# A change to a kernel

A Trainium2 kernel in Tile for eight cores. Each change is traced through the code before it is run; then its result is given, and at the end why.

## The inputs

From the reference program:

~~~python
kernel_name = 'mk_adaln_ffn_d1_seqx_r2_a36507'
~~~

The reference program's inputs, by name, type and shape, before any split over the cores:

~~~text
x: bfloat16 [4, 1024, 1024]
fside_BxSxS_0: bfloat16 [4, 1024, 1024]
cond_512: bfloat16 [4, 256]
L0_cond_w: bfloat16 [1024]
L0_cond_u: bfloat16 [1024]
L0_ffn_weight: bfloat16 [1024, 1024]
L0_ffn_bias: bfloat16 [1024]
~~~

## The kernel

This version passes the check below.

~~~python
from concourse import mybir, bass
from concourse.libnrt import PhysicalAddress, logical_to_physical_core_id, get_dma_mask_from_physical
from concourse.masks import make_identity
AF = mybir.ActivationFunctionType
OP = mybir.AluOpType
AX = mybir.AxisListType
ET = mybir.EngineType
BF = mybir.dt.bfloat16
F32 = mybir.dt.float32
CORES = ("core_a", "core_b", "hbm")
NB = 4
def input_shard_spec():
    return {
        "x": (None, CORES, None),
        "fside_BxSxS_0": (None, None, CORES),
        "L0_cond_w": (CORES,),
        "L0_cond_u": (CORES,),
        "L0_ffn_weight": (CORES, None),
    }
def kernel(tc, ins, outs):
    nc = tc.nc
    V, S, G, T, SP = nc.vector, nc.scalar, nc.gpsimd, nc.tensor, nc.sync
    x, kv, cond = ins["x"], ins["fside_BxSxS_0"], ins["cond_512"]
    w, u = ins["L0_cond_w"], ins["L0_cond_u"]
    wt, bias = ins["L0_ffn_weight"], ins["L0_ffn_bias"]
    out = outs[0]
    groups = [list(range(8))]
    with (
        tc.sbuf_pool(name="const", bufs=1) as cp,
        tc.sbuf_pool(name="work", bufs=2) as wp,
        tc.psum_pool(name="ptr", bufs=1) as ptr,
        tc.psum_pool(name="pu", bufs=3) as pu,
        tc.psum_pool(name="pf", bufs=2) as pf,
        tc.psum_pool(name="po", bufs=2) as po,
    ):
        wall = cp.tile([128, 8, 1024], BF, name="wall")
        arecv = [cp.tile([128, 8, 128], BF, name=f"arecv{b}") for b in range(NB)]
        orecv = [cp.tile([128, 7, 1024], BF, name=f"orecv{b}") for b in range(NB)]
        kload = [cp.tile([128, 8, 128], BF, name=f"kload{b}") for b in range(NB)]
        xrow = [cp.tile([128, 1024], BF, name=f"xrow{b}") for b in range(NB)]
        wsb = cp.tile([128, 1024], BF, name="wsb")
        biasr = cp.tile([1, 1024], BF, name="biasr")
        condr = cp.tile([NB, 256], BF, name="condr")
        wu = cp.tile([128, 2], BF, name="wu")
        def load_k(b):
            SP.dma_start(out=kload[b][:], in_=kv[b].rearrange("(p j) c -> p j c", j=8))
        def load_x(b):
            SP.dma_start(out=xrow[b][:], in_=x[b])
        with tc.manual_schedule(engines={ET.SP}):
            load_k(0)
            SP.dma_start(out=wu[:, 0:1], in_=w[:].rearrange("(c o) -> c o", o=1))
            SP.dma_start(out=wu[:, 1:2], in_=u[:].rearrange("(c o) -> c o", o=1))
            SP.dma_start(out=condr[:], in_=cond[:, :])
            SP.dma_start(out=wsb[:], in_=wt[:, :])
            load_k(1)
            load_x(0)
            load_x(1)
            SP.dma_start(out=biasr[:], in_=bias[:].rearrange("(o f) -> o f", o=1))
            load_x(2)
            load_x(3)
            load_k(2)
            load_k(3)
        pid = nc.partition_id()
        ident = cp.tile([128, 128], BF, name="ident")
        make_identity(nc, ident[:])
        ones = cp.tile([NB, 128], F32, name="ones")
        onesb = cp.tile([1, 128], BF, name="onesb")
        sums = cp.tile([NB, 1], F32, name="sums")
        sdiag = cp.tile([NB, NB], F32, name="sdiag")
        tf = cp.tile([128, NB], F32, name="tf")
        dec = cp.tile([128, NB], F32, name="dec")
        dec2 = cp.tile([128, NB], F32, name="dec2")
        fac = cp.tile([128, NB], F32, name="fac")
        lnfac = cp.tile([128, NB], F32, name="lnfac")
        cap = cp.tile([128, NB], F32, name="cap")
        wuf = cp.tile([128, 3], F32, name="wuf")
        e1 = cp.tile([128, 1], F32, name="e1")
        tiny = cp.tile([128, 1], F32, name="tiny")
        diag = cp.tile([128, NB, 128], BF, name="diag")
        asum = cp.tile([128, 1], F32, name="asum")
        al2 = cp.tile([128, 1], F32, name="al2")
        sgn = cp.tile([128, 1024], BF, name="sgn")
        wdiag = cp.tile([128, 128], BF, name="wdiag")
        wmine = cp.tile([128, 1024], BF, name="wmine")
        biasb = cp.tile([128, 1024], BF, name="biasb")
        sig = [cp.tile([128, 8, 128], BF, name=f"sig{b}") for b in range(NB)]
        xb = [cp.tile([128, 1024], F32, name=f"xb{b}") for b in range(NB)]
        st = [dict() for _ in range(NB)]
        with (
            tc.collective(
                replica_groups=groups,
                shared_outs=[wall[:]] + [t[:] for t in arecv] + [t[:] for t in orecv],
                sems=1 + 2 * NB,
            ) as cc,
            tc.manual_schedule(engines={ET.Activation}),
        ):
            sw, sa, so = cc.sems[0], cc.sems[1 : 1 + NB], cc.sems[1 + NB :]
            def consts():
                V.memset(tiny[:], 1e-19)
                V.memset(ones[:], 1.0)
                V.memset(onesb[:], 1.0)
                V.tensor_copy(wuf[:, 0:2], wu[:])
                V.tensor_scalar(wuf[:, 2:3], wu[:, 1:2], -1.0, 30.0, OP.mult, OP.add)
                S.activation(e1[:], wuf[:, 0:1], AF.Exp)
                S.activation(e1[:], e1[:], AF.Exp, scale=-1.0)
                V.tensor_reduce(sums[:], condr[:], AX.X, OP.add)
                V.tensor_scalar(sdiag[:], ident[0:NB, 0:NB], sums[:, 0:1], None, OP.mult)
                pc = pu.tile([128, NB], F32, name="pc", tag="u")
                T.matmul(pc[:], ones[:], sdiag[:], start=True, stop=True)
                V.tensor_scalar(tf[:], pc[:], -1.0, 80.0, OP.mult, OP.min)
                S.activation(tf[:], tf[:], AF.Exp)
                V.tensor_scalar(tf[:], tf[:], 1.0, None, OP.add)
                V.reciprocal(tf[:], tf[:])
                V.tensor_scalar(dec[:], tf[:], 0.5, 0.5, OP.mult, OP.add)
                V.tensor_scalar(dec[:], dec[:], e1[:, 0:1], None, OP.mult)
                V.tensor_tensor(dec2[:], dec[:], dec[:], OP.mult)
                V.tensor_scalar(fac[:], tf[:], 0.2, 0.8, OP.mult, OP.add)
                V.tensor_scalar(cap[:], fac[:], 1e8, None, OP.mult)
                S.activation(lnfac[:], fac[:], AF.Ln)
                for b in range(NB):
                    V.tensor_scalar(diag[:, b, :], ident[:], dec[:, b : b + 1], None, OP.mult)
            def weights():
                V.tensor_reduce(asum[:], wsb[:], AX.X, OP.add, apply_absolute_value=True)
                V.tensor_scalar(al2[:], asum[:], 2.0 / 1024.0, None, OP.mult)
                V.tensor_scalar(sgn[:], wsb[:], 0.0, 0.5, OP.is_ge, OP.subtract)
                V.tensor_scalar(wdiag[:], ident[:], al2[:, 0:1], None, OP.mult)
                for h in range(2):
                    pw = pu.tile([128, 512], F32, name="pw", tag="u")
                    for i in range(4):
                        cb = h * 4 + i
                        T.matmul(pw[:, i * 128 : (i + 1) * 128], sgn[:, cb * 128 : (cb + 1) * 128], wdiag[:], start=True, stop=True)
                    S.activation(wmine[:, h * 512 : (h + 1) * 512], pw[:], AF.Copy)
                inc = cc.remote_dma_broadcast_einops(wall[:], wmine[:], remote_sem=sw, repeat="R p f -> S p R f")
                cc.wait_inc(sw, inc, acquire=[wall[:]])
            def bias_rows():
                for h in range(2):
                    pb = pu.tile([128, 512], F32, name="pb", tag="u")
                    T.matmul(pb[:], onesb[:], biasr[:, h * 512 : (h + 1) * 512], start=True, stop=True)
                    S.activation(biasb[:, h * 512 : (h + 1) * 512], pb[:], AF.Copy)
            def sigmoid(b):
                pt = ptr.tile([128, 8, 128], BF, name="pt")
                for j in range(8):
                    T.transpose(pt[:, j, :], xrow[b][:, j * 128 : (j + 1) * 128], ident[:])
                S.activation(sig[b][:], pt[:], AF.Sigmoid)
            def front(b):
                pt = ptr.tile([128, 2, 4, 128], BF, name="pt")
                for j in range(8):
                    T.transpose(pt[:, j % 2, j // 2, :], kload[b][:, j, :], ident[:])
                v = wp.tile([128, 2, 512], BF, name="v")
                S.activation(v[:].rearrange("c e (p j) -> c e j p", j=4), pt[:], AF.Copy)
                kc = wp.tile([128, 2, 512], BF, name="kc")
                V.tensor_scalar(kc[:], v[:], 30.0, None, OP.min)
                kc2 = wp.tile([128, 2, 512], F32, name="kc2")
                G.tensor_scalar(kc2[:], v[:], wuf[:, 2:3], -3.3e38, OP.min, OP.max)
                ek = wp.tile([128, 2, 512], BF, name="ek")
                S.activation(ek[:], kc[:], AF.Exp)
                ekv = wp.tile([128, 2, 512], BF, name="ekv")
                V.tensor_tensor(ekv[:], ek[:], v[:], OP.mult)
                euk = wp.tile([128, 2, 512], BF, name="euk")
                S.activation(euk[:], kc2[:], AF.Exp, bias=wuf[:, 1:2])
                eukv = wp.tile([128, 2, 512], BF, name="eukv")
                G.tensor_tensor(eukv[:], euk[:], v[:], OP.mult)
                st[b].update(d=ek, n=ekv, cd=euk, cn=eukv)
            def scan(b, nm, back):
                d, src = diag[:, b, :], st[b][nm]
                a2 = dec2[:, b : b + 1].broadcast_to([128, 512])
                up = pu.tile([128, 512], F32, name="up", tag="u")
                res = wp.tile([128, 512], BF, name=f"r{nm}{int(back)}")
                if not back:
                    T.matmul(up[:], ident[:], src[:, 0, :], start=True, stop=False)
                    T.matmul(up[:, 1:512], d, src[:, 1, 0:511], start=False, stop=True)
                    V.tensor_tensor_scan(res[:], a2, up[:], 0.0, OP.mult, OP.add)
                else:
                    T.matmul(up[:], ident[:], src[:, 1, :], start=True, stop=False)
                    T.matmul(up[:, 0:511], d, src[:, 0, 1:512], start=False, stop=True)
                    V.tensor_tensor_scan(res[:, ::-1], a2, up[:, ::-1], 0.0, OP.mult, OP.add)
                st[b][nm + str(int(back))] = res
            def combine(b, nm, e):
                d, ctr = diag[:, b, :], st[b]["c" + nm]
                fe, bo = st[b][nm + "0"], st[b][nm + "1"]
                ps = pf.tile([128, 512], F32, name="ps", tag="f")
                first, second = (fe, bo) if e == 0 else (bo, fe)
                T.matmul(ps[:], ident[:], ctr[:, e, :], start=True, stop=False)
                T.matmul(ps[:], ident[:], first[:], start=False, stop=False)
                T.matmul(ps[:], d, second[:], start=False, stop=True)
                return ps
            def fin_den(b):
                lns = []
                for e in range(2):
                    ps = combine(b, "d", e)
                    ln = wp.tile([128, 512], F32, name=f"ln{e}")
                    S.activation(ln[:], ps[:], AF.Ln, bias=tiny[:, 0:1])
                    lns.append(ln)
                rqs = []
                for e in range(2):
                    rq = wp.tile([128, 512], BF, name=f"rq{e}")
                    S.activation(rq[:], lns[e][:], AF.Exp, scale=-1.0, bias=lnfac[:, b : b + 1])
                    rqs.append(rq)
                st[b]["rq"] = rqs
            def fin_num(b):
                at = wp.tile([128, 8, 128], BF, name="at")
                atv = at[:].rearrange("c s q -> c (s q)").rearrange("c (m e) -> c e m", e=2)
                for e in range(2):
                    ps = combine(b, "n", e)
                    V.scalar_tensor_tensor(atv[:, e, :], st[b]["rq"][e][:], cap[:, b : b + 1], ps[:], OP.min, OP.mult)
                inc = cc.remote_dma_broadcast_einops(arecv[b][:], at[:], remote_sem=sa[b], rearrange="R p S q -> S p R q")
                cc.wait_inc(sa[b], inc, acquire=[arecv[b][:]])
            def ffn(b):
                G.tensor_tensor(xb[b][:], xrow[b][:], biasb[:], OP.add)
                am = wp.tile([128, 8, 128], BF, name="am")
                V.tensor_tensor(am[:], arecv[b][:], sig[b][:], OP.mult)
                ob = wp.tile([128, 1024], BF, name="ob")
                for h in range(2):
                    ps = po.tile([128, 512], F32, name="pout")
                    for r in range(8):
                        T.matmul(ps[:], am[:, r, :], wall[:, 4 * h : 4 * h + 4, r * 128 : (r + 1) * 128], start=r == 0, stop=r == 7)
                    V.tensor_tensor(ob[:, h * 512 : (h + 1) * 512], ps[:], xb[b][:, h * 512 : (h + 1) * 512], OP.add)
                for arm in tc.SwitchCoreId([ET.Pool], n=128):
                    rank = arm.logical % 8
                    base = arm.logical - rank
                    node = arm.node_id_4
                    if rank == 0:
                        n = 0
                        for k in range(1, 8):
                            src = logical_to_physical_core_id(base + k, node)
                            n += bin(get_dma_mask_from_physical(src, arm.pa.phys)).count("1")
                        cc.wait_entry_barrier(synchronizes=[])
                        cc.wait_inc(so[b], n, acquire=[orecv[b][:]])
                    else:
                        dst = PhysicalAddress.from_phys(logical_to_physical_core_id(base, node), node_id=node)
                        cc.remote_dma(
                            orecv[b][:, rank - 1, :],
                            ob[:],
                            remote_sem=so[b],
                            pid=dst.pnc,
                            routing_id=dst.rid,
                            dma_engine_mask=get_dma_mask_from_physical(arm.pa.phys, dst.phys),
                        )
                ov = out[b].rearrange("(r q) o -> q r o", q=128)
                with tc.If(pid == 0):
                    SP.dma_start(out=ov[:, 0, :], in_=ob[:])
                    SP.dma_start(out=ov[:, 1:8, :], in_=orecv[b][:])
            S.preload_act_table_set("natural_log_exp_and_others")
            consts()
            front(0)
            weights()
            front(1)
            scan(0, "d", 0)
            scan(0, "d", 1)
            scan(0, "n", 0)
            scan(0, "n", 1)
            bias_rows()
            for b in range(NB):
                sigmoid(b)
            S.preload_act_table_set("natural_log_exp_and_others")
            for b in range(NB):
                fin_den(b)
                if b + 2 < NB:
                    front(b + 2)
                fin_num(b)
                if b + 1 < NB:
                    scan(b + 1, "d", 0)
                    scan(b + 1, "d", 1)
                    scan(b + 1, "n", 0)
                    scan(b + 1, "n", 1)
                ffn(b)
~~~

## The check

Each version is built for the chip and then run in the instruction-level simulator with its race detector on. The run must end, and the outputs must be finite and agree with the reference within bounds. A version can fail by a data race, a semaphore race, a deadlock, NaN or inf, wrong values, a read of memory that it has not written, or a refusal by the build. The simulator fills memory that was never written with NaN and refuses most reads of bytes that still belong to an earlier tile. Tile gives a tile its slot at its first write; tiles of one tag take their slots in the order in which the code first writes them, while other ready work may be reordered; a deadlock over slots is found when the kernel is built.

## Change 1, to the kernel above

~~~diff
--- before.py
+++ after.py
@@ -9,6 +9,29 @@
 F32 = mybir.dt.float32
 CORES = ("core_a", "core_b", "hbm")
 NB = 4
+ORDER = """
+Ta0 c1 va0 Tb0 kca0 kcb0 cw cpe c2 eka0 cs ce vb0 ekva0 T1 cu
+c3 wred sl0 id0a0 wsg ekb0 c4 wd euk0 id0b0 sd0a0 wpe1 ekvb0 id10 wcp1 wpe0
+sd0b0 v1 in00 eukvo0 wcp0 sd10 c5 kc1 in10 xb10 wbc T2 sn00 ek1 cde0 eukve0
+ekm1 cdo0 euk1 v2 id01 sn10 lne0 ekv1 X0 lno0 X1 kc2 id11 rqe0 cne0 ek2
+sd01 eukvo1 cno0 sd11 rqo0 in01 eukve1 in11 nme0 tabS nmo0 xb12 cde1 a2a0 sig0 cdo1
+sn01 X2 xb01 sig1 id02 sn11 X3 sl2 xb02 g00 id12 g10 sig2 xb00 f0a0 sd02
+f0b0 sig3 ekv2 f1a0 o00 tabE f1b0 snd00 lne1 sd12 cne1 rqe1 o10 xb11 lno1 in02
+snd10 in12 nme1 euk2 cno1 eukve2 T3 sn02 rqo1 cde2 nmo1 v3 a2a1 sn12 lne2 cdo2
+rqe2 eukvo2 kc3 lno2 cne2 g01 rqo2 cno2 nme2 ek3 nmo2 f0a1 g11 a2a2 id03 sl3
+f0b1 ekv3 f1a1 sd03 euk3 o01 id13 in03 snd01 f1b1 sd13 eukve3 in13 o11 cde3 g02
+sn03 cdo3 g12 lne3 lno3 f0a2 sn13 snd11 rqo3 f0b2 rqe3 eukvo3 cne3 o02 cno3 nme3
+snd02 f1a2 nmo3 a2a3 f1b2 xb03 o12 g03 g13 snd12 f0a3 xb13 f0b3 o03 f1a3 snd03
+f1b3 o13 snd13
+""".split()
+GATE = 'VGGV'
+WCOPY = 'S'
+EKV_POOL = '123'
+EUK = 'dass'
+C4 = 'G'
+WRED = 'S'
+WSG = 'V'
+E30 = 10686474581524.463
 def input_shard_spec():
     return {
         "x": (None, CORES, None),
@@ -28,193 +51,282 @@
     with (
         tc.sbuf_pool(name="const", bufs=1) as cp,
         tc.sbuf_pool(name="work", bufs=2) as wp,
-        tc.psum_pool(name="ptr", bufs=1) as ptr,
-        tc.psum_pool(name="pu", bufs=3) as pu,
+        tc.psum_pool(name="ptr", bufs=2) as ptr,
+        tc.psum_pool(name="pu", bufs=2) as pu,
         tc.psum_pool(name="pf", bufs=2) as pf,
         tc.psum_pool(name="po", bufs=2) as po,
     ):
         wall = cp.tile([128, 8, 1024], BF, name="wall")
         arecv = [cp.tile([128, 8, 128], BF, name=f"arecv{b}") for b in range(NB)]
         orecv = [cp.tile([128, 7, 1024], BF, name=f"orecv{b}") for b in range(NB)]
-        kload = [cp.tile([128, 8, 128], BF, name=f"kload{b}") for b in range(NB)]
+        kload0 = [cp.tile([128, 4, 128], BF, name=f"kload0{h}") for h in range(2)]
+        kload = [None] + [cp.tile([128, 8, 128], BF, name=f"kload{b}") for b in range(1, NB)]
         xrow = [cp.tile([128, 1024], BF, name=f"xrow{b}") for b in range(NB)]
         wsb = cp.tile([128, 1024], BF, name="wsb")
-        biasr = cp.tile([1, 1024], BF, name="biasr")
         condr = cp.tile([NB, 256], BF, name="condr")
         wu = cp.tile([128, 2], BF, name="wu")
+        biasb = cp.tile([128, 1024], BF, name="biasb")
+        def load_k0(h):
+            SP.dma_start(out=kload0[h][:], in_=kv[0, h * 512 : (h + 1) * 512].rearrange("(p j) c -> p j c", j=4))
         def load_k(b):
             SP.dma_start(out=kload[b][:], in_=kv[b].rearrange("(p j) c -> p j c", j=8))
-        def load_x(b):
-            SP.dma_start(out=xrow[b][:], in_=x[b])
         with tc.manual_schedule(engines={ET.SP}):
-            load_k(0)
+            load_k0(0)
+            SP.dma_start(out=condr[:], in_=cond[:, :])
+            load_k0(1)
             SP.dma_start(out=wu[:, 0:1], in_=w[:].rearrange("(c o) -> c o", o=1))
             SP.dma_start(out=wu[:, 1:2], in_=u[:].rearrange("(c o) -> c o", o=1))
-            SP.dma_start(out=condr[:], in_=cond[:, :])
+            load_k(1)
             SP.dma_start(out=wsb[:], in_=wt[:, :])
-            load_k(1)
-            load_x(0)
-            load_x(1)
-            SP.dma_start(out=biasr[:], in_=bias[:].rearrange("(o f) -> o f", o=1))
-            load_x(2)
-            load_x(3)
+            for b in range(NB):
+                SP.dma_start(out=xrow[b][:], in_=x[b])
+            SP.dma_start(out=biasb[:], in_=bias[:].rearrange("(o f) -> o f", o=1).broadcast_to([128, 1024]))
             load_k(2)
             load_k(3)
-        pid = nc.partition_id()
+        pid = SP.partition_id()
         ident = cp.tile([128, 128], BF, name="ident")
         make_identity(nc, ident[:])
-        ones = cp.tile([NB, 128], F32, name="ones")
-        onesb = cp.tile([1, 128], BF, name="onesb")
-        sums = cp.tile([NB, 1], F32, name="sums")
-        sdiag = cp.tile([NB, NB], F32, name="sdiag")
-        tf = cp.tile([128, NB], F32, name="tf")
-        dec = cp.tile([128, NB], F32, name="dec")
-        dec2 = cp.tile([128, NB], F32, name="dec2")
-        fac = cp.tile([128, NB], F32, name="fac")
-        lnfac = cp.tile([128, NB], F32, name="lnfac")
-        cap = cp.tile([128, NB], F32, name="cap")
-        wuf = cp.tile([128, 3], F32, name="wuf")
-        e1 = cp.tile([128, 1], F32, name="e1")
-        tiny = cp.tile([128, 1], F32, name="tiny")
+        def small(name, n=NB, p=128):
+            return cp.tile([p, n], F32, name=name)
+        ones, sums, sdiag = small("ones", 128, NB), small("sums", 1, NB), small("sdiag", NB, NB)
+        tf, dec, dec2, fac, lnfac, cap = (small(n) for n in ("tf", "dec", "dec2", "fac", "lnfac", "cap"))
+        slackb, uf, eu, kcap, e1, tiny, thirty, lnhalf, asum, al2 = (
+            small(n, 1) for n in ("slackb", "uf", "eu", "kcap", "e1", "tiny", "thirty", "lnhalf", "asum", "al2")
+        )
         diag = cp.tile([128, NB, 128], BF, name="diag")
-        asum = cp.tile([128, 1], F32, name="asum")
-        al2 = cp.tile([128, 1], F32, name="al2")
         sgn = cp.tile([128, 1024], BF, name="sgn")
         wdiag = cp.tile([128, 128], BF, name="wdiag")
         wmine = cp.tile([128, 1024], BF, name="wmine")
-        biasb = cp.tile([128, 1024], BF, name="biasb")
         sig = [cp.tile([128, 8, 128], BF, name=f"sig{b}") for b in range(NB)]
+        dummy = cp.tile([128, 512], BF, name="dummy")
         xb = [cp.tile([128, 1024], F32, name=f"xb{b}") for b in range(NB)]
         st = [dict() for _ in range(NB)]
+        g = {}
+        ops = {}
         with (
             tc.collective(
                 replica_groups=groups,
                 shared_outs=[wall[:]] + [t[:] for t in arecv] + [t[:] for t in orecv],
-                sems=1 + 2 * NB,
+                sems=1 + 3 * NB,
             ) as cc,
-            tc.manual_schedule(engines={ET.Activation}),
+            tc.manual_schedule(engines={ET.Activation, ET.PE, ET.DVE, ET.Pool, ET.SP}),
         ):
             sw, sa, so = cc.sems[0], cc.sems[1 : 1 + NB], cc.sems[1 + NB :]
-            def consts():
-                V.memset(tiny[:], 1e-19)
-                V.memset(ones[:], 1.0)
-                V.memset(onesb[:], 1.0)
-                V.tensor_copy(wuf[:, 0:2], wu[:])
-                V.tensor_scalar(wuf[:, 2:3], wu[:, 1:2], -1.0, 30.0, OP.mult, OP.add)
-                S.activation(e1[:], wuf[:, 0:1], AF.Exp)
-                S.activation(e1[:], e1[:], AF.Exp, scale=-1.0)
+            def warm(n):
+                ps = po.tile([128, 512], F32, name="pout")
+                for _ in range(n):
+                    T.matmul(ps[:], dummy[:, 0:128], dummy[:], start=True, stop=True)
+            def c1():
                 V.tensor_reduce(sums[:], condr[:], AX.X, OP.add)
                 V.tensor_scalar(sdiag[:], ident[0:NB, 0:NB], sums[:, 0:1], None, OP.mult)
-                pc = pu.tile([128, NB], F32, name="pc", tag="u")
-                T.matmul(pc[:], ones[:], sdiag[:], start=True, stop=True)
-                V.tensor_scalar(tf[:], pc[:], -1.0, 80.0, OP.mult, OP.min)
+            def cpe():
+                g["pc"] = pu.tile([128, NB], F32, name="pc", tag="u")
+                T.matmul(g["pc"][:], ones[:], sdiag[:], start=True, stop=True)
+            def cw():
+                S.activation(e1[:], wu[:, 0:1], AF.Exp)
+                S.activation(e1[:], e1[:], AF.Exp, scale=-1.0, bias=lnhalf[:, 0:1])
+            def c2():
+                V.tensor_scalar(tf[:], g["pc"][:], -1.0, 80.0, OP.mult, OP.min)
+            def ce():
                 S.activation(tf[:], tf[:], AF.Exp)
+            def c3():
                 V.tensor_scalar(tf[:], tf[:], 1.0, None, OP.add)
                 V.reciprocal(tf[:], tf[:])
-                V.tensor_scalar(dec[:], tf[:], 0.5, 0.5, OP.mult, OP.add)
-                V.tensor_scalar(dec[:], dec[:], e1[:, 0:1], None, OP.mult)
+                V.tensor_scalar(dec[:], tf[:], 1.0, e1[:, 0:1], OP.add, OP.mult)
+                V.tensor_scalar(diag[:, 0, :], ident[:], dec[:, 0:1], None, OP.mult)
                 V.tensor_tensor(dec2[:], dec[:], dec[:], OP.mult)
-                V.tensor_scalar(fac[:], tf[:], 0.2, 0.8, OP.mult, OP.add)
-                V.tensor_scalar(cap[:], fac[:], 1e8, None, OP.mult)
+            def cs():
+                V.tensor_copy(uf[:], wu[:, 1:2])
+                V.tensor_scalar(slackb[:], uf[:], -1.0, 30.0, OP.mult, OP.add)
+                V.tensor_scalar(kcap[:], slackb[:], 30.0, 88.0, OP.max, OP.min)
+            def cu():
+                S.activation(eu[:], uf[:], AF.Exp)
+            def c4():
+                eng = G if C4 == "G" else V
+                eng.tensor_scalar(fac[:], tf[:], 0.2, 0.8, OP.mult, OP.add)
+                eng.tensor_scalar(cap[:], fac[:], 1e8, None, OP.mult)
+                for b in range(1, NB):
+                    eng.tensor_scalar(diag[:, b, :], ident[:], dec[:, b : b + 1], None, OP.mult)
+            def c5():
                 S.activation(lnfac[:], fac[:], AF.Ln)
-                for b in range(NB):
-                    V.tensor_scalar(diag[:, b, :], ident[:], dec[:, b : b + 1], None, OP.mult)
-            def weights():
-                V.tensor_reduce(asum[:], wsb[:], AX.X, OP.add, apply_absolute_value=True)
+            def wred():
+                if WRED == "S":
+                    S.activation(wmine[:], wsb[:], AF.Abs, accum_out=asum[:, 0:1])
+                else:
+                    V.tensor_reduce(asum[:], wsb[:], AX.X, OP.add, apply_absolute_value=True)
+            def wsg():
+                (G if WSG == "G" else V).tensor_scalar(sgn[:], wsb[:], 0.0, 0.5, OP.is_ge, OP.subtract)
+            def wd():
                 V.tensor_scalar(al2[:], asum[:], 2.0 / 1024.0, None, OP.mult)
-                V.tensor_scalar(sgn[:], wsb[:], 0.0, 0.5, OP.is_ge, OP.subtract)
                 V.tensor_scalar(wdiag[:], ident[:], al2[:, 0:1], None, OP.mult)
-                for h in range(2):
-                    pw = pu.tile([128, 512], F32, name="pw", tag="u")
-                    for i in range(4):
-                        cb = h * 4 + i
-                        T.matmul(pw[:, i * 128 : (i + 1) * 128], sgn[:, cb * 128 : (cb + 1) * 128], wdiag[:], start=True, stop=True)
-                    S.activation(wmine[:, h * 512 : (h + 1) * 512], pw[:], AF.Copy)
+            def wpe(h):
+                g[h] = po.tile([128, 512], F32, name="pout")
+                for i in range(4):
+                    cb = h * 4 + i
+                    T.matmul(g[h][:, i * 128 : (i + 1) * 128], sgn[:, cb * 128 : (cb + 1) * 128], wdiag[:], start=True, stop=True)
+            def wcp(h):
+                cols = slice(h * 512, (h + 1) * 512)
+                if WCOPY == "S":
+                    S.activation(wmine[:, cols], g[h][:], AF.Copy)
+                else:
+                    V.tensor_copy(wmine[:, cols], g[h][:])
+            def wbc():
                 inc = cc.remote_dma_broadcast_einops(wall[:], wmine[:], remote_sem=sw, repeat="R p f -> S p R f")
                 cc.wait_inc(sw, inc, acquire=[wall[:]])
-            def bias_rows():
-                for h in range(2):
-                    pb = pu.tile([128, 512], F32, name="pb", tag="u")
-                    T.matmul(pb[:], onesb[:], biasr[:, h * 512 : (h + 1) * 512], start=True, stop=True)
-                    S.activation(biasb[:, h * 512 : (h + 1) * 512], pb[:], AF.Copy)
-            def sigmoid(b):
+            def sig_t(b):
                 pt = ptr.tile([128, 8, 128], BF, name="pt")
                 for j in range(8):
                     T.transpose(pt[:, j, :], xrow[b][:, j * 128 : (j + 1) * 128], ident[:])
-                S.activation(sig[b][:], pt[:], AF.Sigmoid)
-            def front(b):
+                st[b]["sigt"] = pt
+            def sigmoid(b):
+                S.activation(sig[b][:], st[b]["sigt"][:], AF.Sigmoid)
+            def tiles0():
+                st[0]["pt"] = ptr.tile([128, 2, 2, 2, 128], BF, name="pt")
+                for n, bufs in (("v", 3), ("kc", 2), ("E", 2), ("ekv", 2)):
+                    st[0][n] = wp.tile([128, 2, 512], BF, name=n, bufs=bufs)
+                st[0]["ek"] = st[0]["E"]
+            def half(n, h, split=False):
+                t = st[0][n][:, :, 256 * h : 256 * h + 256]
+                return t.rearrange("c e (p j) -> c e j p", j=2) if split else t
+            def t0(h):
+                if h == 0:
+                    tiles0()
+                for j in range(4):
+                    T.transpose(st[0]["pt"][:, h, j % 2, j // 2, :], kload0[h][:, j, :], ident[:])
+            def kc0(h):
+                V.tensor_scalar(half("kc", h, True), st[0]["pt"][:, h], 30.0, None, OP.min)
+            def v0(h):
+                S.activation(half("v", h, True), st[0]["pt"][:, h], AF.Copy)
+            def ek0(h):
+                S.activation(half("ek", h), half("kc", h), AF.Exp)
+            def ekv0(h):
+                V.tensor_tensor(half("ekv", h), half("ek", h), half("v", h), OP.mult)
+            def id00(h):
+                ek = st[0]["ek"]
+                if h == 0:
+                    st[0]["ud0"] = pu.tile([128, 512], F32, name="up", tag="u")
+                up = st[0]["ud0"]
+                T.matmul(up[:, 256 * h : 256 * h + 256], ident[:], ek[:, 0, 256 * h : 256 * h + 256], start=True, stop=False)
+                lo = 1 if h == 0 else 256
+                T.matmul(up[:, lo : 256 * h + 256], diag[:, 0, :], ek[:, 1, lo - 1 : 256 * h + 255], start=False, stop=True)
+            def sd00(h):
+                a2 = dec2[:, 0:1].broadcast_to([128, 256])
+                if h == 0:
+                    st[0]["rd0"] = wp.tile([128, 512], BF, name="rd0")
+                res = st[0]["rd0"]
+                cols = slice(256 * h, 256 * h + 256)
+                V.tensor_tensor_scan(
+                    res[:, cols], a2, st[0]["ud0"][:, cols], 0.0 if h == 0 else res[:, 255:256], OP.mult, OP.add
+                )
+            def front_t(b):
                 pt = ptr.tile([128, 2, 4, 128], BF, name="pt")
                 for j in range(8):
                     T.transpose(pt[:, j % 2, j // 2, :], kload[b][:, j, :], ident[:])
-                v = wp.tile([128, 2, 512], BF, name="v")
-                S.activation(v[:].rearrange("c e (p j) -> c e j p", j=4), pt[:], AF.Copy)
-                kc = wp.tile([128, 2, 512], BF, name="kc")
-                V.tensor_scalar(kc[:], v[:], 30.0, None, OP.min)
-                kc2 = wp.tile([128, 2, 512], F32, name="kc2")
-                G.tensor_scalar(kc2[:], v[:], wuf[:, 2:3], -3.3e38, OP.min, OP.max)
-                ek = wp.tile([128, 2, 512], BF, name="ek")
-                S.activation(ek[:], kc[:], AF.Exp)
-                ekv = wp.tile([128, 2, 512], BF, name="ekv")
-                V.tensor_tensor(ekv[:], ek[:], v[:], OP.mult)
-                euk = wp.tile([128, 2, 512], BF, name="euk")
-                S.activation(euk[:], kc2[:], AF.Exp, bias=wuf[:, 1:2])
-                eukv = wp.tile([128, 2, 512], BF, name="eukv")
-                G.tensor_tensor(eukv[:], euk[:], v[:], OP.mult)
-                st[b].update(d=ek, n=ekv, cd=euk, cn=eukv)
-            def scan(b, nm, back):
-                d, src = diag[:, b, :], st[b][nm]
-                a2 = dec2[:, b : b + 1].broadcast_to([128, 512])
+                st[b]["pt"] = pt
+            def front_v(b):
+                v = wp.tile([128, 2, 512], BF, name="v", bufs=3)
+                S.activation(v[:].rearrange("c e (p j) -> c e j p", j=4), st[b]["pt"][:], AF.Copy)
+                st[b]["v"] = v
+            def front_kc(b):
+                st[b]["kc"] = wp.tile([128, 2, 512], BF, name="kc")
+                V.tensor_scalar(st[b]["kc"][:], st[b]["v"][:], kcap[:, 0:1] if EUK[b] == "a" else 30.0, None, OP.min)
+            def front_ek(b):
+                st[b]["ek"] = st[b]["E"] = wp.tile([128, 2, 512], BF, name="E")
+                S.activation(st[b]["ek"][:], st[b]["kc"][:], AF.Exp)
+            def front_ekm(b):
+                st[b]["ek"] = wp.tile([128, 2, 512], BF, name="ekm")
+                V.tensor_scalar(st[b]["ek"][:], st[b]["E"][:], E30, None, OP.min)
+            def front_ekv(b):
+                st[b]["ekv"] = wp.tile([128, 2, 512], BF, name="ekv")
+                eng = G if str(b) in EKV_POOL else V
+                eng.tensor_tensor(st[b]["ekv"][:], st[b]["ek"][:], st[b]["v"][:], OP.mult)
+            def front_sl(b):
+                st[b]["sl"] = wp.tile([128, 2, 512], F32, name="slack")
+                if EUK[b] == "d":
+                    V.tensor_scalar(st[b]["sl"][:], st[b]["v"][:], uf[:, 0:1], 30.0, OP.add, OP.min)
+                else:
+                    S.activation(st[b]["sl"][:], st[b]["v"][:], AF.Relu, scale=-1.0, bias=slackb[:, 0:1])
+            def front_euk(b):
+                st[b]["euk"] = wp.tile([128, 2, 512], BF, name="euk")
+                if EUK[b] == "a":
+                    V.tensor_scalar(st[b]["euk"][:], st[b]["E"][:], eu[:, 0:1], E30, OP.mult, OP.min)
+                elif EUK[b] == "d":
+                    S.activation(st[b]["euk"][:], st[b]["sl"][:], AF.Exp)
+                else:
+                    S.activation(st[b]["euk"][:], st[b]["sl"][:], AF.Exp, scale=-1.0, bias=thirty[:, 0:1])
+            def front_eukv(b, e):
+                if "eukv" not in st[b]:
+                    st[b]["eukv"] = wp.tile([128, 2, 512], BF, name="eukv")
+                G.tensor_tensor(st[b]["eukv"][:, e, :], st[b]["euk"][:, e, :], st[b]["v"][:, e, :], OP.mult)
+            SRC = {"d": "ek", "n": "ekv"}
+            def inject(b, nm, back):
+                d, src = diag[:, b, :], st[b][SRC[nm]]
                 up = pu.tile([128, 512], F32, name="up", tag="u")
-                res = wp.tile([128, 512], BF, name=f"r{nm}{int(back)}")
                 if not back:
                     T.matmul(up[:], ident[:], src[:, 0, :], start=True, stop=False)
                     T.matmul(up[:, 1:512], d, src[:, 1, 0:511], start=False, stop=True)
-                    V.tensor_tensor_scan(res[:], a2, up[:], 0.0, OP.mult, OP.add)
                 else:
                     T.matmul(up[:], ident[:], src[:, 1, :], start=True, stop=False)
                     T.matmul(up[:, 0:511], d, src[:, 0, 1:512], start=False, stop=True)
+                st[b][f"u{nm}{back}"] = up
+            def scan(b, nm, back):
+                a2 = dec2[:, b : b + 1].broadcast_to([128, 512])
+                up = st[b][f"u{nm}{back}"]
+                res = wp.tile([128, 512], BF, name=f"r{nm}{back}")
+                if not back:
+                    V.tensor_tensor_scan(res[:], a2, up[:], 0.0, OP.mult, OP.add)
+                else:
                     V.tensor_tensor_scan(res[:, ::-1], a2, up[:, ::-1], 0.0, OP.mult, OP.add)
-                st[b][nm + str(int(back))] = res
+                st[b][f"r{nm}{back}"] = res
             def combine(b, nm, e):
-                d, ctr = diag[:, b, :], st[b]["c" + nm]
-                fe, bo = st[b][nm + "0"], st[b][nm + "1"]
+                d, ctr = diag[:, b, :], st[b]["euk" if nm == "d" else "eukv"]
+                fe, bo = st[b][f"r{nm}0"], st[b][f"r{nm}1"]
                 ps = pf.tile([128, 512], F32, name="ps", tag="f")
-                first, second = (fe, bo) if e == 0 else (bo, fe)
                 T.matmul(ps[:], ident[:], ctr[:, e, :], start=True, stop=False)
-                T.matmul(ps[:], ident[:], first[:], start=False, stop=False)
-                T.matmul(ps[:], d, second[:], start=False, stop=True)
-                return ps
-            def fin_den(b):
-                lns = []
-                for e in range(2):
-                    ps = combine(b, "d", e)
-                    ln = wp.tile([128, 512], F32, name=f"ln{e}")
-                    S.activation(ln[:], ps[:], AF.Ln, bias=tiny[:, 0:1])
-                    lns.append(ln)
-                rqs = []
-                for e in range(2):
-                    rq = wp.tile([128, 512], BF, name=f"rq{e}")
-                    S.activation(rq[:], lns[e][:], AF.Exp, scale=-1.0, bias=lnfac[:, b : b + 1])
-                    rqs.append(rq)
-                st[b]["rq"] = rqs
-            def fin_num(b):
-                at = wp.tile([128, 8, 128], BF, name="at")
-                atv = at[:].rearrange("c s q -> c (s q)").rearrange("c (m e) -> c e m", e=2)
-                for e in range(2):
-                    ps = combine(b, "n", e)
-                    V.scalar_tensor_tensor(atv[:, e, :], st[b]["rq"][e][:], cap[:, b : b + 1], ps[:], OP.min, OP.mult)
-                inc = cc.remote_dma_broadcast_einops(arecv[b][:], at[:], remote_sem=sa[b], rearrange="R p S q -> S p R q")
+                T.matmul(ps[:], d if e else ident[:], fe[:], start=False, stop=False)
+                T.matmul(ps[:], ident[:] if e else d, bo[:], start=False, stop=True)
+                st[b][f"c{nm}{e}"] = ps
+            def ln(b, e):
+                st[b][f"ln{e}"] = wp.tile([128, 512], F32, name=f"ln{e}")
+                S.activation(st[b][f"ln{e}"][:], st[b][f"cd{e}"][:], AF.Ln, bias=tiny[:, 0:1])
+            def rq(b, e):
+                st[b][f"rq{e}"] = wp.tile([128, 512], BF, name=f"rq{e}")
+                S.activation(st[b][f"rq{e}"][:], st[b][f"ln{e}"][:], AF.Exp, scale=-1.0, bias=lnfac[:, b : b + 1])
+            def num(b, e):
+                if "at" not in st[b]:
+                    st[b]["at"] = wp.tile([128, 8, 128], BF, name="at")
+                atv = st[b]["at"][:].rearrange("c s q -> c (s q)").rearrange("c (m e) -> c e m", e=2)
+                V.scalar_tensor_tensor(atv[:, e, :], st[b][f"rq{e}"][:], cap[:, b : b + 1], st[b][f"cn{e}"][:], OP.min, OP.mult)
+            def a2a(b):
+                inc = cc.remote_dma_broadcast_einops(arecv[b][:], st[b]["at"][:], remote_sem=sa[b], rearrange="R p S q -> S p R q")
                 cc.wait_inc(sa[b], inc, acquire=[arecv[b][:]])
-            def ffn(b):
-                G.tensor_tensor(xb[b][:], xrow[b][:], biasb[:], OP.add)
-                am = wp.tile([128, 8, 128], BF, name="am")
-                V.tensor_tensor(am[:], arecv[b][:], sig[b][:], OP.mult)
-                ob = wp.tile([128, 1024], BF, name="ob")
-                for h in range(2):
-                    ps = po.tile([128, 512], F32, name="pout")
-                    for r in range(8):
-                        T.matmul(ps[:], am[:, r, :], wall[:, 4 * h : 4 * h + 4, r * 128 : (r + 1) * 128], start=r == 0, stop=r == 7)
-                    V.tensor_tensor(ob[:, h * 512 : (h + 1) * 512], ps[:], xb[b][:, h * 512 : (h + 1) * 512], OP.add)
+            def xbias(b, h):
+                cols = slice(h * 512, (h + 1) * 512)
+                G.tensor_tensor(xb[b][:, cols], xrow[b][:, cols], biasb[:, cols], OP.add)
+            def gate(b, h):
+                if "am" not in st[b]:
+                    st[b]["am"] = wp.tile([128, 8, 128], BF, name="am")
+                blk = slice(4 * h, 4 * h + 4)
+                eng = V if GATE[b] == "V" else G
+                eng.tensor_tensor(st[b]["am"][:, blk, :], arecv[b][:, blk, :], sig[b][:, blk, :], OP.mult)
+            def ffn(b, h, part):
+                if part == 0:
+                    st[b][f"po{h}"] = po.tile([128, 512], F32, name="pout")
+                for r in range(4 * part, 4 * part + 4):
+                    T.matmul(
+                        st[b][f"po{h}"][:],
+                        st[b]["am"][:, r, :],
+                        wall[:, 4 * h : 4 * h + 4, r * 128 : (r + 1) * 128],
+                        start=r == 0,
+                        stop=r == 7,
+                    )
+            def ffn_out(b, h):
+                if "ob" not in st[b]:
+                    st[b]["ob"] = wp.tile([128, 1024], BF, name="ob")
+                cols = slice(h * 512, (h + 1) * 512)
+                V.tensor_tensor(st[b]["ob"][:, cols], st[b][f"po{h}"][:], xb[b][:, cols], OP.add)
+            def send(b, h):
+                sem, cols, ob = so[2 * b + h], slice(h * 512, (h + 1) * 512), st[b]["ob"]
                 for arm in tc.SwitchCoreId([ET.Pool], n=128):
                     rank = arm.logical % 8
                     base = arm.logical - rank
@@ -225,42 +337,56 @@
                             src = logical_to_physical_core_id(base + k, node)
                             n += bin(get_dma_mask_from_physical(src, arm.pa.phys)).count("1")
                         cc.wait_entry_barrier(synchronizes=[])
-                        cc.wait_inc(so[b], n, acquire=[orecv[b][:]])
+                        cc.wait_inc(sem, n, acquire=[orecv[b][:, :, cols]])
                     else:
                         dst = PhysicalAddress.from_phys(logical_to_physical_core_id(base, node), node_id=node)
                         cc.remote_dma(
-                            orecv[b][:, rank - 1, :],
-                            ob[:],
-                            remote_sem=so[b],
+                            orecv[b][:, rank - 1, cols],
+                            ob[:, cols],
+                            remote_sem=sem,
                             pid=dst.pnc,
                             routing_id=dst.rid,
                             dma_engine_mask=get_dma_mask_from_physical(arm.pa.phys, dst.phys),
                         )
                 ov = out[b].rearrange("(r q) o -> q r o", q=128)
                 with tc.If(pid == 0):
-                    SP.dma_start(out=ov[:, 0, :], in_=ob[:])
-                    SP.dma_start(out=ov[:, 1:8, :], in_=orecv[b][:])
+                    SP.dma_start(out=ov[:, 0, cols], in_=ob[:, cols])
+                    SP.dma_start(out=ov[:, 1:8, cols], in_=orecv[b][:, :, cols])
+            for f in (c1, cpe, cw, c2, ce, c3, cs, cu, c4, c5, wred, wsg, wd, wbc):
+                ops[f.__name__] = f
+            ops["tabS"] = lambda: S.preload_act_table_set("sigmoid_and_others")
+            ops["tabE"] = lambda: S.preload_act_table_set("natural_log_exp_and_others")
+            def add(name, f, *args):
+                ops[name] = lambda: f(*args)
+            for h in range(2):
+                add(f"wpe{h}", wpe, h)
+                add(f"wcp{h}", wcp, h)
+                for nm, f in (("T", t0), ("kc", kc0), ("v", v0), ("ek", ek0), ("ekv", ekv0), ("id0", id00), ("sd0", sd00)):
+                    add(f"{nm}{'ab'[h]}0", f, h)
+            for b in range(NB):
+                for nm, f in (
+                    ("T", front_t), ("v", front_v), ("kc", front_kc), ("ek", front_ek), ("ekv", front_ekv),
+                    ("ekm", front_ekm), ("sl", front_sl), ("euk", front_euk), ("X", sig_t), ("sig", sigmoid), ("a2a", a2a),
+                ):
+                    add(f"{nm}{b}", f, b)
+                for h in range(2):
+                    e = "eo"[h]
+                    for nm in "dn":
+                        add(f"i{nm}{h}{b}", inject, b, nm, h)
+                        add(f"s{nm}{h}{b}", scan, b, nm, h)
+                        add(f"c{nm}{e}{b}", combine, b, nm, h)
+                    for nm, f in (("eukv", front_eukv), ("ln", ln), ("rq", rq), ("nm", num)):
+                        add(f"{nm}{e}{b}", f, b, h)
+                    for nm, f in (("g", gate), ("xb", xbias), ("o", ffn_out), ("snd", send)):
+                        add(f"{nm}{h}{b}", f, b, h)
+                    add(f"f{h}a{b}", ffn, b, h, 0)
+                    add(f"f{h}b{b}", ffn, b, h, 1)
             S.preload_act_table_set("natural_log_exp_and_others")
-            consts()
-            front(0)
-            weights()
-            front(1)
-            scan(0, "d", 0)
-            scan(0, "d", 1)
-            scan(0, "n", 0)
-            scan(0, "n", 1)
-            bias_rows()
-            for b in range(NB):
-                sigmoid(b)
-            S.preload_act_table_set("natural_log_exp_and_others")
-            for b in range(NB):
-                fin_den(b)
-                if b + 2 < NB:
-                    front(b + 2)
-                fin_num(b)
-                if b + 1 < NB:
-                    scan(b + 1, "d", 0)
-                    scan(b + 1, "d", 1)
-                    scan(b + 1, "n", 0)
-                    scan(b + 1, "n", 1)
-                ffn(b)
+            V.memset(dummy[:], 0.0)
+            V.memset(lnhalf[:], -0.6931471805599453)
+            V.memset(tiny[:], 1e-19)
+            V.memset(thirty[:], 30.0)
+            V.memset(ones[:], 1.0)
+            warm(7)
+            for name in ORDER:
+                ops[name]()
~~~

### Trace

1. The diff in order.
 - Constants: `ORDER`, the engine selectors and `E30`.
 - Pools: `ptr` 1 to 2, `pu` 3 to 2.
 - Loads: batch 0's `kload` becomes two `kload0` halves; `biasr` goes and `biasb` is filled by a broadcast DMA; loads are reordered.
 - `pid` comes from SP.
 - Small tiles and `dummy` are new; `sems` becomes `1 + 3 * NB`; five engines are scheduled manually.
 - Constants and weights are split into small functions.
 - Batch 0's front and first scan run in halves; the `euk` forms vary by batch.
 - Gate, ffn, output and send run in halves, with semaphore `so[2 * b + h]`.
 - The calls run from `ORDER`.

2. Space. PSUM: `pt` is 8·128·2 = 2048 B, one bank, so the pools take 2+2+2+2 = 8 banks, all there are. SBUF const: wall 16384, arecv 8192, orecv 57344, kload 8192, xrow 8192, sig 8192, xb 16384, the 2048 B tiles wsb, biasb, sgn and wmine 8192, and ident, ones, diag, wdiag, dummy and condr 3584, plus under 1 KiB of small tiles: about 135300. Work: v 6144; kc, E, ekv, ekm, euk, eukv 24576; slack 8192; scan results 8192; ln 8192; rq 4096; at, am, ob 12288; sum 71680. The total is near 207000 against about 208 KiB (the Trainium skill, SBUF page: 224 KiB less 16 KiB). It fits by about 6 KB.

3. Layout of the halves. Row 512h+4p+j has parity j%2 and pair index 256h+2p+j//2. `pt[:, h, j % 2, j // 2, :]` is read as `c e j p`, and the target is `(p j)` with j=2 at column 256h+2p+j//2. They agree for h=0, p=0 (column 0) and for h=1, p=127, j=3 (column 511).

4. Do V and S collide on batch 0's `pt` bank? `va0` and `kca0` both read it while `Tb0` writes the other half. They are one tile, and Tile serializes same-bank pairs on two engines. Program order is Ta0, va0, Tb0, kca0, so the chain is acyclic.

5. Does `id0b0` spoil the first half? `id0a0` writes columns 0:256 with start, then adds at 1:256 from `ek[:, 1, 0:255]`, which closes that group. `id0b0` starts at 256:512, clearing the bank's bits but not its data (PSUM page), then adds 256:512 from `ek[:, 1, 255:511]`. No later matmul adds to columns 0:256. `sd0a0` reads intact sums.

6. The second half-scan starts from `res[:, 255:256]`, bf16, where the full scan carried its own state. `sd0a0` precedes `sd0b0`, and Tile tracks the read. The Trainium skill's VectorE page allows a [P,1] operand in its own dtype. One rounding of the carry is comparable to the rounding of the stored results.

7. Slots of `pu`: pc, ud0, id10, in00, in10, id01, id11, in01, in11, id02 and so on. Each needs the reader two back, earlier in `ORDER`. id10: c2 is earlier. in00: sd0a0 and sd0b0 are earlier. in10: sd10. id01: sn00. id11: sn10. in01: sd01. id02: sn01. in12: sd12. id03: sn02. in13: sd13 stands just before. Two slots suffice.

8. Slots of `ptr`: Ta0, T1, T2, X0, X1, X2, X3, T3. X0 follows v1, X1 follows v2, X2 follows sig0, X3 follows sig1, T3 follows sig2. `po`: warm, wpe1, wpe0, f0a0, f1a0, f0a1 onward. The warm tile has no reader, only matmuls; f0a0 follows wcp1, f1a0 follows wcp0, f0a1 follows o00, f1a2 follows o11, f1a3 follows o12. `pf`: cne0 follows lne0, cde1 follows nme0, cdo2 follows nmo1, cde3 follows nme2. No cycle.

9. SBUF slots. v has three: v3 follows eukve0. E: ek3 follows ekm1 and euk1. euk: euk2 follows cdo0 and euk3 follows cdo1. eukv: eukve2 follows cno0. am: g02 follows f1b0, g03 follows f1b1. ob: o02 follows snd10, o03 follows snd11. at: nme2 follows a2a0.

10. Is anything used before it is made? diag 0 comes from c3 before id0a0; diag 1..3 from c4 before id01; lnfac from c5 before rqe0; uf from cs before sl0 and cu; eu from cu before euk1; sgn and wdiag before wpe1; both wcp before wbc. sl2 precedes euk2 and sl3 precedes euk3. All eight xb pieces precede their `o` pieces. f0b1 follows g11. Every batch has its pieces in the list.

11. Arithmetic. `e1` now holds 0.5·exp(-exp(w)), so (tf+1)·e1 equals the old `dec`. Batch 0: exp(min(v+u, 30)). Batches 2 and 3: exp(30 − relu(30−u−v)), the same. Batch 1: E = exp(min(v, kcap)), with kcap between 30 and 88, stays finite in bf16; min with E30 gives the old ek, and E·e^u capped at E30 gives euk. The combine operands swap only order.

12. Operands. Pool takes SBUF only: c4, ekv, eukv, xbias and the gates all qualify. `wred` writes its elementwise result to `wmine`, which both wcp calls overwrite later on the same engine; the accumulator goes to fp32 `asum`. The scans and `num` have one PSUM tensor each. `biasb` repeats a DRAM source, which the DMA page allows. Relu is filler in every set, and between tabS and tabE ScalarE runs only sigmoid and Relu.

13. Send semaphores. 13 sems less 5 leave 8, indices 0 to 7; each half has its own, so no two sends share a count. Rank 0 acquires `orecv[b][:, :, cols]`, and each sender writes those columns of its own row. Could rank 0, held in snd00, starve peers? They need only wall and a2a0 to reach snd00, both issued earlier. The predicate uses an SP register and only SP DMAs sit under it; each store reads `ob` and `orecv` columns written before it.

14. Forecast: no fault found. The riskiest access is `sd0b0`'s bf16 initial value beside the shared bank; `sd0a0` earlier on V and the closed first group cover it. What remains is builder behaviour for `SP.partition_id()` and the bf16 start value. A pass is expected.

Verdict before the run: it passes the check (chance of passing: 82 in 100).

### Result

The version passed the check.

## Why change 1 passed

A near version read memory that it had not written, or went out of bounds:

~~~text
concourse.bass_interp.WorkerFailure: Worker process crashed during simulation: 1 (exit code 1), 2 (exit code 1), 3 (exit code 1), 4 (exit code 1), 5 (exit code 1), 6 (exit code 1), 7 (exit code 1), 8 (exit code 1)
Worker 1 raised RuntimeError: Attempt to read data for sbuf tensor slackb_167 (id: 38) accessed memory that's uninitialized
(The other workers' errors are in this exception's `raised`, and on stderr.)
~~~

From that version to this one (the hunks that bear on the fault; 4 others are left out):

~~~diff
--- before.py
+++ after.py
@@ -11,20 +11,26 @@
 NB = 4
 ORDER = """
-Ta0 c1 va0 Tb0 kca0 cw cpe kcb0 c2 eka0 vb0 ekva0 T1 ce sl0 c3
-id0a0 ekb0 wred id0b0 id10 euk0 c4 v1 wsg sl1 eukve0 ekvb0 wpe0 sd0a0 wpe1 wcp0
-xb01 kc1 T2 wcp1 sd0b0 ek1 X0 xb02 in00 wbc v2 sd10 in10 sn00 euk1 eukvo0
-X1 kc2 id01 ek2 xb03 ekv1 cde0 lne0 eukvo1 cdo0 sn10 lno0 sd01 id11 rqe0 eukve1
-cne0 rqo0 sd11 cno0 xb12 tabS in01 nme0 in11 xb00 nmo0 cde1 a2a0 sn01 sig0 cdo1
-X2 xb10 sig1 ekv2 id02 g00 X3 g10 xb13 sig2 f0a0 sig3 xb11 sn11 f0b0 tabE
-id12 sd02 lne1 f1a0 o00 lno1 f1b0 rqe1 snd00 sd12 rqo1 cne1 o10 sl2 cno1 nme1
-snd10 in02 euk2 in12 nmo1 a2a1 T3 v3 sn02 cde2 c5 g01 eukve2 cdo2 kc3 lne2
-g11 ek3 eukvo2 f0a1 sn12 f0b1 rqe2 id03 lno2 o01 cne2 rqo2 cno2 ekv3 sd03 id13
-snd01 sl3 in03 nmo2 nme2 f1a1 euk3 a2a2 f1b1 sd13 eukve3 cde3 o11 in13 g02 lne3
-sn03 cdo3 lno3 snd11 f0a2 sn13 rqo3 g12 cne3 rqe3 eukvo3 f0b2 nme3 cno3 o02 f1a2
-nmo3 snd02 a2a3 f1b2 o12 g03 g13 snd12 f0a3 f0b3 o03 f1a3 snd03 f1b3 o13 snd13
+Ta0 c1 va0 Tb0 kca0 kcb0 cw cpe c2 eka0 cs ce vb0 ekva0 T1 cu
+c3 wred sl0 id0a0 wsg ekb0 c4 wd euk0 id0b0 sd0a0 wpe1 ekvb0 id10 wcp1 wpe0
+sd0b0 v1 in00 eukvo0 wcp0 sd10 c5 kc1 in10 xb10 wbc T2 sn00 ek1 cde0 eukve0
+ekm1 cdo0 euk1 v2 id01 sn10 lne0 ekv1 X0 lno0 X1 kc2 id11 rqe0 cne0 ek2
+sd01 eukvo1 cno0 sd11 rqo0 in01 eukve1 in11 nme0 tabS nmo0 xb12 cde1 a2a0 sig0 cdo1
+sn01 X2 xb01 sig1 id02 sn11 X3 sl2 xb02 g00 id12 g10 sig2 xb00 f0a0 sd02
+f0b0 sig3 ekv2 f1a0 o00 tabE f1b0 snd00 lne1 sd12 cne1 rqe1 o10 xb11 lno1 in02
+snd10 in12 nme1 euk2 cno1 eukve2 T3 sn02 rqo1 cde2 nmo1 v3 a2a1 sn12 lne2 cdo2
+rqe2 eukvo2 kc3 lno2 cne2 g01 rqo2 cno2 nme2 ek3 nmo2 f0a1 g11 a2a2 id03 sl3
+f0b1 ekv3 f1a1 sd03 euk3 o01 id13 in03 snd01 f1b1 sd13 eukve3 in13 o11 cde3 g02
+sn03 cdo3 g12 lne3 lno3 f0a2 sn13 snd11 rqo3 f0b2 rqe3 eukvo3 cne3 o02 cno3 nme3
+snd02 f1a2 nmo3 a2a3 f1b2 xb03 o12 g03 g13 snd12 f0a3 xb13 f0b3 o03 f1a3 snd03
+f1b3 o13 snd13
 """.split()
-GATE = 'VVGV'
+GATE = 'VGGV'
 WCOPY = 'S'
-EKV_POOL = '3'
+EKV_POOL = '123'
+EUK = 'dass'
+C4 = 'G'
+WRED = 'S'
+WSG = 'V'
+E30 = 10686474581524.463
 def input_shard_spec():
     return {
@@ -125,5 +131,4 @@
                 S.activation(tf[:], tf[:], AF.Exp)
             def c3():
-                V.tensor_scalar(slackb[:], wu[:, 1:2], -1.0, 30.0, OP.mult, OP.add)
                 V.tensor_scalar(tf[:], tf[:], 1.0, None, OP.add)
                 V.reciprocal(tf[:], tf[:])
@@ -131,16 +136,27 @@
                 V.tensor_scalar(diag[:, 0, :], ident[:], dec[:, 0:1], None, OP.mult)
                 V.tensor_tensor(dec2[:], dec[:], dec[:], OP.mult)
+            def cs():
+                V.tensor_copy(uf[:], wu[:, 1:2])
+                V.tensor_scalar(slackb[:], uf[:], -1.0, 30.0, OP.mult, OP.add)
+                V.tensor_scalar(kcap[:], slackb[:], 30.0, 88.0, OP.max, OP.min)
+            def cu():
+                S.activation(eu[:], uf[:], AF.Exp)
             def c4():
+                eng = G if C4 == "G" else V
+                eng.tensor_scalar(fac[:], tf[:], 0.2, 0.8, OP.mult, OP.add)
+                eng.tensor_scalar(cap[:], fac[:], 1e8, None, OP.mult)
                 for b in range(1, NB):
-                    V.tensor_scalar(diag[:, b, :], ident[:], dec[:, b : b + 1], None, OP.mult)
-                V.tensor_scalar(fac[:], tf[:], 0.2, 0.8, OP.mult, OP.add)
-                V.tensor_scalar(cap[:], fac[:], 1e8, None, OP.mult)
+                    eng.tensor_scalar(diag[:, b, :], ident[:], dec[:, b : b + 1], None, OP.mult)
             def c5():
                 S.activation(lnfac[:], fac[:], AF.Ln)
             def wred():
-                V.tensor_reduce(asum[:], wsb[:], AX.X, OP.add, apply_absolute_value=True)
+                if WRED == "S":
+                    S.activation(wmine[:], wsb[:], AF.Abs, accum_out=asum[:, 0:1])
+                else:
+                    V.tensor_reduce(asum[:], wsb[:], AX.X, OP.add, apply_absolute_value=True)
             def wsg():
+                (G if WSG == "G" else V).tensor_scalar(sgn[:], wsb[:], 0.0, 0.5, OP.is_ge, OP.subtract)
+            def wd():
                 V.tensor_scalar(al2[:], asum[:], 2.0 / 1024.0, None, OP.mult)
-                V.tensor_scalar(sgn[:], wsb[:], 0.0, 0.5, OP.is_ge, OP.subtract)
                 V.tensor_scalar(wdiag[:], ident[:], al2[:, 0:1], None, OP.mult)
             def wpe(h):
@@ -223,8 +243,16 @@
             def front_sl(b):
                 st[b]["sl"] = wp.tile([128, 2, 512], F32, name="slack")
-                S.activation(st[b]["sl"][:], st[b]["v"][:], AF.Relu, scale=-1.0, bias=slackb[:, 0:1])
+                if EUK[b] == "d":
+                    V.tensor_scalar(st[b]["sl"][:], st[b]["v"][:], uf[:, 0:1], 30.0, OP.add, OP.min)
+                else:
+                    S.activation(st[b]["sl"][:], st[b]["v"][:], AF.Relu, scale=-1.0, bias=slackb[:, 0:1])
             def front_euk(b):
                 st[b]["euk"] = wp.tile([128, 2, 512], BF, name="euk")
-                S.activation(st[b]["euk"][:], st[b]["sl"][:], AF.Exp, scale=-1.0, bias=thirty[:, 0:1])
+                if EUK[b] == "a":
+                    V.tensor_scalar(st[b]["euk"][:], st[b]["E"][:], eu[:, 0:1], E30, OP.mult, OP.min)
+                elif EUK[b] == "d":
+                    S.activation(st[b]["euk"][:], st[b]["sl"][:], AF.Exp)
+                else:
+                    S.activation(st[b]["euk"][:], st[b]["sl"][:], AF.Exp, scale=-1.0, bias=thirty[:, 0:1])
             def front_eukv(b, e):
                 if "eukv" not in st[b]:
@@ -325,5 +353,5 @@
                     SP.dma_start(out=ov[:, 0, cols], in_=ob[:, cols])
                     SP.dma_start(out=ov[:, 1:8, cols], in_=orecv[b][:, :, cols])
-            for f in (c1, cpe, cw, c2, ce, c3, c4, c5, wred, wsg, wbc):
+            for f in (c1, cpe, cw, c2, ce, c3, cs, cu, c4, c5, wred, wsg, wd, wbc):
                 ops[f.__name__] = f
             ops["tabS"] = lambda: S.preload_act_table_set("sigmoid_and_others")
~~~

The weak place is the order of small constants against their first readers, because `ORDER` fixes what is traced first. In the near version `slackb` was written only in `c3`, while its list ran `ce sl0 c3`, and its `front_sl` always read `bias=slackb[:, 0:1]` on ScalarE. The read therefore came before any write in program order, so Tile had no write-then-read dependency to enforce. The message names that tile: "sbuf tensor slackb_167" is "uninitialized". The message names no instruction, but `sl0` is the only reader of `slackb` that the near list puts before `c3`.

This version writes the values in `cs`: `V.tensor_copy(uf[:], wu[:, 1:2])`, then `slackb`, then `kcap`. Its list runs `cs ce vb0 ekva0 T1 cu c3 wred sl0`. With `EUK = 'dass'`, `sl0` takes the `"d"` branch and reads `uf[:, 0:1]`, not `slackb`. The first `slackb` reader on ScalarE is `sl2`, much later; `kc1`, the only `kcap` reader, also follows `cs`, and `cu` precedes `euk1`.

The rule comes from the check's text and the message: a read such as `sl0`'s of its bias, of bytes that no earlier instruction wrote, fails. That rule is met for every new tile here.

The trace in hindsight. Step 10 decided it: "uf from cs before sl0 and cu" is the ordering the near version lacked for `slackb`. It did not follow `slackb` to `sl2` or `kcap` to `kc1`; both orders hold. Step 14 put the main risk at `sd0b0`, whereas the near run failed over a constant.

Step 7's "sd13 stands just before" is one entry off: the list reads `sd13 eukve3 in13`. The slot order still holds. The other counts recompute: about 207000 bytes against about 208 KiB, eight PSUM banks, 13 semaphores with eight for sends. Step 13 asks about rank 0 "held in snd00", but `cc.wait_inc` there only declares the coming count and holds no engine; rank 0's later accesses to the acquired `orecv` columns, such as the SP store, wait for it.

The pass settles the doubts of step 14, for the build and simulator: `SP.partition_id()` and the bf16 start value of the scan were accepted. Behaviour on the chip was not run.

To carry over. When a change drives operations from a hand-written order list, find for each small constant tile the entry that first writes it and check that it stands before every entry that reads it, taking the branch each batch selects.
